# A change to a kernel

A Trainium2 kernel in raw Bass. Each change is traced through the code before it is run; then its result is given, and at the end why.

## The inputs

From the reference program:

~~~python
kernel_name = 'mk_audio_tower_d2_tok_aud1d768_r4_a55e33'
~~~

The reference program's inputs, by name, type and shape:

~~~text
x: float32 [32, 40000]
L0_tok_mel_filters: float32 [40, 51]
L0_tok_dct: float32 [13, 40]
L0_tok_w_proj: float32 [13, 192]
L0_tok_b_proj: float32 [192]
L0_attn_proj_w: float32 [192, 192]
L0_attn_proj_b: float32 [192]
L0_ffn_router_w: float32 [8, 192]
L0_ffn_router_b: float32 [8]
L0_ffn_expert_w: float32 [8, 192, 192]
L0_ffn_expert_b: float32 [8, 192]
L1_attn_Wk: float32 [192, 192]
L1_attn_Wq: float32 [192, 192]
L1_attn_Wv: float32 [192, 192]
L1_ffn_enc_w: float32 [192, 64]
L1_ffn_enc_b: float32 [64]
L1_ffn_sw_w: float32 [64, 8]
L1_ffn_sw_b: float32 [8]
L1_ffn_w1: float32 [8, 192, 64]
L1_ffn_b1: float32 [8, 64]
L1_ffn_w2: float32 [8, 64, 192]
L1_ffn_b2: float32 [8, 192]
~~~

## The kernel

This version passes the check below. Parts that the changes do not touch are left out, as marked.

~~~python
from contextlib import ExitStack
import concourse.bass as bass
from concourse import mybir
# ... lines 4 to 10 stand in the diff
FRAME, HOP = 100, 160
TOKENS = 1 + (AUDIO - FRAME) // HOP
T = TOKENS // 2
BINS = FRAME // 2 + 1
MEL, MFCC = 40, 13
C = 192
CH = C // 2
QUERIES = 64
# ... lines 19 to 24 stand in the diff
FIRST_LOOPED = 8
END_LOOPED = CLIPS
def tower(nc, x, dft, ident, iota, expert_rows, mel_w, dct_w, embed_w, attn_w, attn_b,
          router_w, expert_w, wq, wk, wv, enc_w, switch_w, w1, w2, b2, out):
    frames = x.rearrange("b (t p n) -> b p t n", t=2, n=HOP)
    out_tokens = out.rearrange("b (t p) c -> b p t c", t=2)
    with ExitStack() as ctx:
        def sb(name, shape, dt=F32):
            return ctx.enter_context(nc.sbuf_tensor(name, shape, dt))
        def ps(name, shape, dt=F32):
            return ctx.enter_context(nc.psum_tensor(name, shape, dt))
        def sem(name):
            return ctx.enter_context(nc.semaphore(name))
        dft_sb = sb("dft_sb", [FRAME, 2 * BINS])
# ... lines 39 to 62 stand in the diff
        frame_sb = [sb(f"frame_sb{i}", [T, 2, FRAME]) for i in range(2)]
# ... lines 64 to 72 left out
        y0_t = sb("y0_t", [CH, 2, TOKENS])
        probs_b = sb("probs_b", [T, 2, QUERIES])
        rsum_b = sb("rsum_b", [QUERIES, 1])
# ... lines 76 to 82 stand in the diff
        top_exp = sb("top_exp", [T, 2, 8])
        exp_sum = sb("exp_sum", [T, 2])
        denom = sb("denom", [T, 2])
        denom1 = sb("denom1", [T, 2])
# ... lines 87 to 93 left out
        y2 = sb("y2", [T, 2, C])
        y2_sq = sb("y2_sq", [T, 2, C])
        clip_sums = sb("clip_sums", [T, 2, 2])
        clip_moments = sb("clip_moments", [128, 2])
        mean_sq = sb("mean_sq", [128, 1])
# ... lines 99 to 106 stand in the diff
        probs_t = sb("probs_t", [T, 2, TOKENS])
        sum_d = sb("sum_d", [T, 2])
# ... lines 109 to 124 stand in the diff
        bank_a = ps("bank_a", [128, 512])
        bank_b = ps("bank_b", [128, 512])
        bank_c = ps("bank_c", [128, 512])
        bank_d = ps("bank_d", [128, 512])
        bank_d2 = ps("bank_d2", [128, 512])
        bank_e = ps("bank_e", [128, 512])
        bank_x = [ps(f"bank_x{i}", [128, 512]) for i in range(2)]
        def halves(bank, rows, n):
# ... lines 133 to 138 stand in the diff
        s_stored = [sem(f"s_stored{i}") for i in range(2)]
        pe_frames, pe_dft, pe_mel, pe_embed = (sem(n) for n in ("pe_frames", "pe_dft", "pe_mel", "pe_embed"))
        pe_y0t, pe_scores_b, pe_mix_b, pe_proj_b = (sem(n) for n in ("pe_y0t", "pe_scores_b", "pe_mix_b", "pe_proj_b"))
        pe_y1t, pe_router, pe_expert = (sem(n) for n in ("pe_y1t", "pe_router", "pe_expert"))
        pe_clip, pe_y2t, pe_qk, pe_values, pe_scores_d, pe_probs_t, pe_mix_d = (
# ... lines 144 to 155 stand in the diff
        ve_moments = [sem(f"ve_moments{k}") for k in range(4)]
        ve_own = sem("ve_own")
        po_rdev = [sem(f"po_rdev{k}") for k in range(4)]
        po_shift2, po_h1, po_h2, po_clip_rdev, po_own = (
# ... lines 160 to 174 left out
        def settled(eng):
            eng.nop(nofuse=True)
        def old(b, back):
            return not isinstance(b, int) or b >= back
        LOADS_SP = [
            (ident_sb[:, :], ident), (dft_sb[:, :], dft), (mel_sb[:, :], mel_w), (dct_sb[:, :], dct_w),
# ... lines 181 to 203 stand in the diff
                    if old(a, 2):
                        sp.wait_ge(pe_frames, a - 1)
                    src = frames[a] if isinstance(a, int) else frames[bass.ds(a, 1)].rearrange(
# ... lines 207 to 218 left out
        def _(pool):
            pool.memset(log_eps[:, :], 1e-6)
            pool.memset(minus_half[:, :], -0.5)
            pool.memset(mean_w[:, :], 1.0 / (TOKENS * C))
# ... lines 223 to 232 stand in the diff
                pool.wait_ge(ve_moments[k], b + 1)
                settled(pool)
                pool.tensor_scalar(var_eps[k][:, :], moments[k][:, :, 1], EPS, None,
                                   ALU.add).then_inc(po_own, 1)
# ... lines 237 to 239 left out
            def step(j, par, clip):
# ... lines 241 to 250 left out
                if d is not None:
                    pool.wait_ge(ve_clip_var, d + 1)
                    settled(pool)
                    pool.tensor_scalar(clip_var_eps[:, :], clip_var[:, :], EPS, None,
                                       ALU.add).then_inc(po_own, 1)
# ... lines 256 to 262 stand in the diff
                    if old(b, 2):
# ... lines 264 to 282 left out
                if x_ is not None:
# ... lines 284 to 290 left out
                    pool.tensor_tensor(shift2[:, :], moments[2][:, :, 0], rdev[2][:, :],
                                       ALU.mult).then_inc(po_own, 1)
                    own = own + 1
                    pool.wait_ge(po_own, own)
                    settled(pool)
# ... lines 296 to 302 stand in the diff
                return j * total - sum(n * STAGES[s] for s, n in counts)
            run(pool, step)
        @block.scalar
# ... lines 306 to 316 stand in the diff
                    act.wait_ge(pe_frames, a + 1)
                    act.activation(frame_t[:, :], bank_a[0:FRAME, 0:TOKENS], ACT.Copy).then_inc(ac_frame_t, 1)
                if b is not None:
                    act.wait_ge(pe_y0t, b + 1)
                    act.activation(y0_t[:, :, :], halves(bank_b, CH, TOKENS), ACT.Copy).then_inc(ac_y0t, 1)
                if c is not None:
                    act.wait_ge(pe_y1t, c + 1)
# ... lines 324 to 337 stand in the diff
                                   bias=log_eps[0:MEL, :]).then_inc(ac_log, 1)
                if b is not None:
                    act.wait_ge(pe_scores_b, b + 1)
                    act.activation(probs_b[QUERIES:T, 0, :], bank_b[QUERIES:T, 0:QUERIES], ACT.Exp,
# ... lines 342 to 352 stand in the diff
                        act.activation(route_exp[:, t, :], best[:, t, :], ACT.Exp, bias=neg_best[:, t:t + 1],
# ... lines 354 to 362 stand in the diff
                    for t in range(2):
                        act.activation(probs_d[:, t, :], bank_d[0:T, t * TOKENS:(t + 1) * TOKENS], ACT.Exp,
                                       bias=neg_max[:, t:t + 1],
                                       accum_out=sum_d[:, t:t + 1]).then_inc(ac_probs_d, 1)
                if e is not None:
# ... lines 368 to 374 stand in the diff
                    act.wait_ge(po_shift2, x_ + 1)
                    if old(x_, 1):
                        act.wait_ge(pe_y2t, x_)
                    for t in range(2):
                        act.activation(y2[:, t, :], h2[xp][:, t, :], ACT.Identity, scale=rdev[2][:, t:t + 1],
                                       bias=shift2[:, t:t + 1], accum_out=clip_sums[:, t, 0:1])
                        last = act.activation(y2_sq[:, t, :], h2[xp][:, t, :], ACT.Square,
                                              scale=rdev[2][:, t:t + 1], bias=shift2[:, t:t + 1],
                                              accum_out=clip_sums[:, t, 1:2])
                    last.then_inc(ac_y2, 1)
            run(act, step)
        @block.tensor
        def _(pe):
# ... lines 388 to 418 stand in the diff
                cp = par
                if a is not None:
                    half_count = (a // 2 + 1) * 16 if isinstance(a, int) else (a + (2 - par)) * 8
                    pe.wait_ge(s_frames[par], half_count)
# ... lines 423 to 428 left out
                if b is not None:
# ... lines 430 to 432 left out
                    transposes(bank_b, y0[bp]).then_inc(pe_y0t, 1)
                if c is not None:
# ... lines 435 to 446 stand in the diff
                    pe.wait_ge(ac_y2, d + 1)
                    if old(d, 1):
                        pe.wait_ge(ve_h3, d)
                    for t in range(2):
# ... lines 451 to 476 stand in the diff
                    for t in range(2):
                        for k in range(2):
                            last = pe.matmul(bank_b[0:T, t * QUERIES:(t + 1) * QUERIES],
                                             y0_t[:, k, t * T:(t + 1) * T], y0_t[:, k, 0:QUERIES],
                                             start=(k == 0), stop=(k == 1))
# ... lines 482 to 510 stand in the diff
                    pe.wait_ge(ac_log, a + 1)
                    for t in range(2):
                        last = pe.matmul(halves(bank_a, T, C)[:, t, :], log_mel[:, t * T:(t + 1) * T],
                                         embed_sb[:, :], start=True, stop=True)
                    last.then_inc(pe_embed, 1)
# ... lines 516 to 522 stand in the diff
                    for i in range(3):
                        kk = QUERIES + (i == 0)
                        last = pe.matmul(bank_b[0:QUERIES, 0:C], mix_b[0:kk, i:C:3],
# ... lines 526 to 536 stand in the diff
                for g in range(2):
                    if e is not None:
                        if g == 0:
                            pe.wait_ge(ve_hot_t, e + 1)
# ... lines 541 to 543 left out
                            pe.wait_ge(ve_masked, 2 * e + 1)
# ... lines 545 to 559 stand in the diff
                        for k in range(2):
                            for t in range(2):
                                last = pe.transpose(bank_d[0:T, k * TOKENS + t * T:k * TOKENS + (t + 1) * T],
                                                    probs_d[:, t, k * T:(k + 1) * T], ident_sb[0:T, 0:T])
# ... lines 564 to 576 left out
                if e is not None:
                    pe.wait_ge(ve_masked, 2 * e + 2)
                    for t in range(2):
                        for n in range(4):
# ... lines 581 to 587 stand in the diff
            run(pe, step)
        @block.vector
# ... lines 590 to 595 stand in the diff
                dve.wait_ge(ve_own, own + 2)
                if old(b, 1):
                    dve.wait_ge(po_shift2 if k == 2 else po_rdev[k], b)
                settled(dve)
# ... lines 600 to 620 left out
            def step(j, par, clip):
# ... lines 622 to 629 left out
                if d is not None:
# ... lines 631 to 633 left out
                    dve.tensor_tensor(mean_sq[:, :], clip_moments[:, 0:1], clip_moments[:, 0:1],
                                      ALU.mult).then_inc(ve_own, 1)
                    dve.wait_ge(ve_own, own + 2)
                    dve.tensor_tensor(clip_var[:, :], clip_moments[:, 1:2], mean_sq[:, :],
# ... lines 638 to 649 stand in the diff
                    own = own + 4
                    dve.wait_ge(ve_own, own)
                    dve.tensor_tensor(pick_hot[:, :, :, :],
                                      iota_sb[0:T, :].unsqueeze(1).unsqueeze(1).to_broadcast([T, 2, 2, EXPERTS]),
# ... lines 654 to 656 left out
                if e is not None:
# ... lines 658 to 661 left out
                    dve.wait_ge(ve_own, own + 2)
                    dve.tensor_scalar(neg_best[:, :], best[:, :, 0], -1.0, None, ALU.mult).then_inc(ve_best, 1)
                    for t in range(2):
                        dve.max_index(best_at[:, t, :], best[:, t, :],
# ... lines 666 to 688 stand in the diff
                    dve.tensor_tensor(pick_w[:, :, :], top_exp[:, :, 0:2],
                                      rdenom[:, :].unsqueeze(2).to_broadcast([T, 2, 2]),
                                      ALU.mult).then_inc(ve_own, 1)
                    dve.wait_ge(ve_own, own + 4)
# ... lines 693 to 699 left out
                if b is not None:
                    dve.wait_ge(pe_mix_b, b + 1)
                    dve.reciprocal(rsum_b[:, :], bank_b[0:QUERIES, C:C + 1]).then_inc(ve_own, 1)
                    own = own + 1
                    dve.wait_ge(ve_own, own)
                    dve.tensor_scalar(mix_b[0:QUERIES, :], bank_b[0:QUERIES, 0:C], rsum_b[:, :], None,
# ... lines 706 to 713 stand in the diff
# ... lines 714 to 807 left out
    def rows(*parts):
        return np.concatenate([np.atleast_2d(p) for p in parts], axis=0)
# ... lines 810 to 851 left out
~~~

## The check

Each version is built for the chip and then run in the instruction-level simulator with its race detector on. The run must end, and the outputs must be finite and agree with the reference within bounds. A version can fail by a data race, a semaphore race, a deadlock, NaN or inf, wrong values, a read of memory that it has not written, or a refusal by the build. The simulator fills memory that was never written with NaN and refuses most reads of bytes that still belong to an earlier tile. The race detector takes semaphore waits and drains, with what follows from them, as order. Queue order serves between TensorE's matmuls and transposes, except in the row-tile case below; on another engine it does not order a compute instruction's write after an earlier compute instruction's read, whatever the distance. It also counts as data races, when nothing orders them, two engines on one PSUM bank and 32-partition quadrant, reads included; two matmuls from different row tiles of one tiling mode into one bank and quadrant; and two Pool instructions in which different Q7 cores both read or both write the same 16 partitions, the cores being counted from each operand's start partition. A wait on an engine's compute instruction covers its earlier compute instructions. Most reads of SBUF or PSUM bytes last written under another tensor's name are refused, padding included.

## Change 1, to the kernel above

~~~diff
--- before.py
+++ after.py
@@ -4,7 +4,7 @@
 ALU = mybir.AluOpType
 ACT = mybir.ActivationFunctionType
 F32 = mybir.dt.float32
-BF16 = mybir.dt.bfloat16
+F16 = mybir.dt.float16
 U32 = mybir.dt.uint32
 AX_X = mybir.AxisListType.X
 CLIPS, AUDIO = 32, 40000
@@ -19,6 +19,13 @@
 EXPERTS = 8
 HID = 64
 EPS = 1e-5
+KA = 128
+KB = C - KA
+BIAS_H, BIAS_L = 64, 96
+KG = BIAS_L + 1
+EXPERT_SCALE = 64.0
+HIDDEN_SCALE = 16.0
+VALUE_SCALE = 64.0
 PAIR = 2 * C
 STAGES = {"A": 0, "B": 1, "C": 2, "X": 3, "D": 4, "E": 5, "store": 6}
 LAST = STAGES["store"]
@@ -39,24 +46,33 @@
         ident_sb = sb("ident_sb", [128, 128])
         iota_sb = sb("iota_sb", [128, EXPERTS])
         rows_f = sb("rows_f", [EXPERTS, EXPERTS * HID])
-        rows_b = sb("rows_b", [EXPERTS, EXPERTS * HID], BF16)
+        rows_h = sb("rows_h", [EXPERTS, EXPERTS * HID], F16)
         mel_sb = sb("mel_sb", [2 * BINS, MEL])
         dct_sb = sb("dct_sb", [MFCC + 1, MEL + 1])
         embed_in = sb("embed_in", [MFCC + 1, C])
         embed_sb = sb("embed_sb", [MEL + 1, C])
         attn_sb = sb("attn_sb", [QUERIES + 1, 3, C])
-        router_sb = sb("router_sb", [CH + 1, 2, EXPERTS])
-        expert_sb = sb("expert_sb", [CH + 1, 2, EXPERTS * C])
+        router_f = sb("router_f", [128, 3, EXPERTS])
+        router_h = sb("router_h", [128, 4, EXPERTS], F16)
+        expert_f = sb("expert_f", [128, 3, EXPERTS * C])
+        expert_h = sb("expert_h", [128, 4, EXPERTS * C], F16)
+        w1_f = sb("w1_f", [128, 3, EXPERTS * HID])
+        w1_h = sb("w1_h", [128, 4, EXPERTS * HID], F16)
+        wv_f = sb("wv_f", [128, 2, C])
+        wv_h = sb("wv_h", [128, 4, C], F16)
+        qk_f = sb("qk_f", [128, 2, 256])
+        qk_h = sb("qk_h", [128, 4, 256], F16)
+        switch_f = sb("switch_f", [128, 3, EXPERTS])
+        switch_h = sb("switch_h", [128, 4, EXPERTS], F16)
         wq_sb = sb("wq_sb", [CH, 2, C])
         wk_sb = sb("wk_sb", [CH, 2, C])
-        qk_sb = sb("qk_sb", [CH, 2, C])
-        wv_sb = sb("wv_sb", [CH, 2, C])
         enc_sb = sb("enc_sb", [HID + 1, C + 1])
         switch_in = sb("switch_in", [HID + 1, EXPERTS])
-        switch_sb = sb("switch_sb", [CH + 1, 2, EXPERTS])
-        w1_sb = sb("w1_sb", [CH + 1, 2, EXPERTS * HID])
         w2_sb = sb("w2_sb", [128, 4, C])
-        b2_sb = sb("b2_sb", [EXPERTS, C])
+        b2_f = sb("b2_f", [72, C])
+        b2_part = [sb(f"b2_part{i}", [72, C], F16) for i in range(3)]
+        b2_rest = [sb(f"b2_rest{i}", [72, C]) for i in range(2)]
+        b2_h = sb("b2_h", [72, C], F16)
         mean_w = sb("mean_w", [T, 128])
         log_eps = sb("log_eps", [128, 1])
         minus_half = sb("minus_half", [128, 2])
@@ -76,7 +92,8 @@
         mix_b = sb("mix_b", [QUERIES + 1, C])
         h1 = [sb(f"h1_{i}", [T, 2, C]) for i in range(2)]
         y1 = sb("y1", [T, 2, C])
-        y1_t = [sb(f"y1_t{i}", [CH + 1, 2, TOKENS]) for i in range(2)]
+        y1_s = [sb(f"y1_s{i}", [128, 3, TOKENS], F16) for i in range(2)]
+        y1_g = [sb(f"y1_g{i}", [128, TOKENS], F16) for i in range(2)]
         top = sb("top", [T, 2, 8])
         top_at = sb("top_at", [T, 2, 8], U32)
         neg_top = sb("neg_top", [T, 2])
@@ -99,8 +116,12 @@
         clip_var = sb("clip_var", [128, 1])
         clip_var_eps = sb("clip_var_eps", [128, 1])
         clip_rdev = sb("clip_rdev", [128, 1])
-        xn_t = sb("xn_t", [CH, 2, TOKENS])
-        qk_t = sb("qk_t", [CH, 2, TOKENS])
+        clip_mean = sb("clip_mean", [128, 1])
+        clip_shift = sb("clip_shift", [128, 1])
+        xn = sb("xn", [T, 2, C])
+        xn_s = sb("xn_s", [128, 3, TOKENS], F16)
+        qk_th = sb("qk_th", [128, 2, TOKENS], F16)
+        qk_tl = sb("qk_tl", [128, 2, TOKENS], F16)
         values = sb("values", [T, 2, C])
         neg_max = sb("neg_max", [T, 2])
         probs_d = sb("probs_d", [T, 2, TOKENS])
@@ -109,16 +130,16 @@
         rsum_d = sb("rsum_d", [T, 2])
         h3 = [sb(f"h3_{i}", [T, 2, C]) for i in range(2)]
         y3 = sb("y3", [T, 2, C])
-        y3_t = sb("y3_t", [CH + 1, 2, TOKENS])
+        y3_s = sb("y3_s", [128, 3, TOKENS], F16)
+        y3_g = sb("y3_g", [128, TOKENS], F16)
         best = sb("best", [T, 2, 8])
         best_at = sb("best_at", [T, 2, 8], U32)
         neg_best = sb("neg_best", [T, 2])
         route_exp = sb("route_exp", [T, 2, 8])
         route_sum = sb("route_sum", [T, 2])
         route_prob = sb("route_prob", [T, 2])
-        hot = sb("hot", [T, 2, EXPERTS])
-        hot_t = sb("hot_t", [EXPERTS, TOKENS])
-        hot_tb = sb("hot_tb", [EXPERTS, TOKENS], BF16)
+        hot = sb("hot", [T, 2, 96])
+        hot_t = sb("hot_t", [72, TOKENS], F16)
         act_h = sb("act_h", [128, 4, TOKENS])
         act_m = sb("act_m", [128, 4, TOKENS])
         out_sb = [sb(f"out_sb{i}", [T, 2, C]) for i in range(2)]
@@ -133,6 +154,10 @@
             return bank[0:rows, 0:2 * n].rearrange("p (t n) -> p t n", t=2)
         s_load = sem("s_load")
         s_ones = sem("s_ones")
+        s_high = sem("s_high")
+        s_split = sem("s_split")
+        s_b2 = sem("s_b2")
+        s_zero = sem("s_zero")
         s_fold = sem("s_fold")
         s_folded = sem("s_folded")
         s_frames = [sem(f"s_frames{i}") for i in range(2)]
@@ -144,12 +169,14 @@
             sem(n) for n in ("pe_clip", "pe_y2t", "pe_qk", "pe_values", "pe_scores_d", "pe_probs_t", "pe_mix_d"))
         pe_y3t, pe_switch, pe_hot_t, pe_mask, pe_hidden, pe_out = (
             sem(n) for n in ("pe_y3t", "pe_switch", "pe_hot_t", "pe_mask", "pe_hidden", "pe_out"))
-        ac_frame_t, ac_power, ac_log, ac_y0t, ac_probs_b, ac_y1t, ac_top_exp = (
-            sem(n) for n in ("ac_frame_t", "ac_power", "ac_log", "ac_y0t", "ac_probs_b", "ac_y1t", "ac_top_exp"))
-        ac_sums, ac_y2, ac_qk, ac_values, ac_probs_d, ac_y3t, ac_route_exp, ac_gelu = (
-            sem(n) for n in ("ac_sums", "ac_y2", "ac_qk", "ac_values", "ac_probs_d", "ac_y3t", "ac_route_exp", "ac_gelu"))
+        ac_frame_t, ac_power, ac_log, ac_y0t, ac_probs_b, ac_y1t, ac_y1g, ac_top_exp = (
+            sem(n) for n in ("ac_frame_t", "ac_power", "ac_log", "ac_y0t", "ac_probs_b", "ac_y1t", "ac_y1g", "ac_top_exp"))
+        ac_y2, ac_xn, ac_xnt, ac_qk, ac_values, ac_probs_d, ac_y3t, ac_y3g, ac_route_exp, ac_gelu = (
+            sem(n) for n in ("ac_y2", "ac_xn", "ac_xnt", "ac_qk", "ac_values", "ac_probs_d", "ac_y3t",
+                             "ac_y3g", "ac_route_exp", "ac_gelu"))
         ve_h0, ve_y0, ve_mix_b, ve_h1, ve_y1, ve_top, ve_mix_w, ve_pair, ve_combined = (
             sem(n) for n in ("ve_h0", "ve_y0", "ve_mix_b", "ve_h1", "ve_y1", "ve_top", "ve_mix_w", "ve_pair", "ve_combined"))
+        ve_y1s, ve_y3s, ve_qk = (sem(n) for n in ("ve_y1s", "ve_y3s", "ve_qk"))
         ve_clip_var, ve_xnt, ve_max_d, ve_probs_t, ve_h3, ve_y3, ve_best, ve_hot, ve_hot_t, ve_masked, ve_out = (
             sem(n) for n in ("ve_clip_var", "ve_xnt", "ve_max_d", "ve_probs_t", "ve_h3", "ve_y3", "ve_best", "ve_hot",
                              "ve_hot_t", "ve_masked", "ve_out"))
@@ -181,23 +208,28 @@
             (embed_in[:, :], embed_w), (iota_sb[:, :], iota), (rows_f[:, :], expert_rows),
             (attn_sb[0:QUERIES, :, :], attn_w.rearrange("(a q) o -> q a o", q=QUERIES)),
             (attn_sb[QUERIES:QUERIES + 1, 0, :], attn_b),
-            (router_sb[:, 0, :], router_w[0:CH + 1, :]),
-            (router_sb[:, 1, :], router_w[CH:C + 1, :]),
-            (enc_sb[:, :], enc_w), (switch_in[:, :], switch_w), (b2_sb[:, :], b2),
-            (expert_sb[0:CH, 0, :], expert_w[0:CH, :]),
-            (expert_sb[:, 1, :], expert_w[CH:C + 1, :]),
+            (enc_sb[:, :], enc_w), (switch_in[:, :], switch_w),
             (wq_sb[:, :, :], wq.rearrange("(t p) n -> p t n", t=2)),
             (wk_sb[:, :, :], wk.rearrange("(t p) n -> p t n", t=2)),
-            (wv_sb[:, :, :], wv.rearrange("(t p) n -> p t n", t=2)),
-            (w1_sb[0:CH, 0, :], w1[0:CH, :]),
-            (w1_sb[:, 1, :], w1[CH:C + 1, :]),
             (w2_sb[:, :, :], w2.rearrange("(t p) n -> p t n", t=4)),
         ]
+        for dst, src in ((router_f, router_w), (wv_f, wv), (w1_f, w1), (expert_f, expert_w)):
+            LOADS_SP += [(dst[:, 0, :], src[0:KA, :]), (dst[0:KB, 1, :], src[KA:C, :]),
+                         (dst[KB:128, 1, :], src[KA:C, :])]
+            if src.shape[0] > C:
+                LOADS_SP += [(dst[p:p + 1, 2, :], src[C:C + 1, :]) for p in (BIAS_H, BIAS_L)]
+        B2_LOADS = [(b2_f[p:p + EXPERTS, :], b2) for p in (0, 32, 64)]
         LOADED = 16 * len(LOADS_SP)
+        SPLITS = [(router_f, router_h, EXPERT_SCALE, True), (wv_f, wv_h, VALUE_SCALE, False),
+                  (w1_f, w1_h, HIDDEN_SCALE, True), (expert_f, expert_h, EXPERT_SCALE, True),
+                  (qk_f, qk_h, 1.0, False), (switch_f, switch_h, 1.0, True)]
         @block.sync
         def _(sp):
             for dst, src in LOADS_SP:
                 sp.dma_start(dst, src).then_inc(s_load, 16)
+            sp.wait_ge(s_zero, 1)
+            for dst, src in B2_LOADS:
+                sp.dma_start(dst, src).then_inc(s_b2, 16)
             def step(j, par, clip):
                 a, e = clip("A"), clip("store")
                 if a is not None:
@@ -223,10 +255,15 @@
             pool.memset(log_mel[:, :], 1.0)
             pool.memset(mix_b[:, :], 1.0)
             pool.memset(probs_b[:, :, :], 0.0)
-            pool.memset(y3_t[:, :, :], 1.0)
+            pool.memset(b2_f[:, :], 0.0).then_inc(s_zero, 1)
+            pool.memset(b2_h[:, :], 0.0)
+            pool.memset(hot[:, :, :], 0.0)
+            for parts in (router_h, expert_h, w1_h, switch_h):
+                pool.memset(parts[:, 3, :], 0.0)
             for i in range(2):
-                pool.memset(y1_t[i][:, :, :], 1.0)
                 pool.memset(y0[i][:, :, :], 1.0)
+            for g in (y1_g[0], y1_g[1], y3_g):
+                pool.memset(g[:, :], 0.0)
             pool.memset(neg_top[:, :], 0.0).then_inc(s_ones, 1)
             pool.wait_ge(s_ones, 1)
             def layernorm(k, b):
@@ -256,7 +293,16 @@
                     own = own + 1
                     pool.wait_ge(po_own, own)
                     pool.tensor_tensor(clip_rdev[:, :], clip_var_eps[:, :], minus_half[:, 0:1],
-                                       ALU.pow).then_inc(po_clip_rdev, 1)
+                                       ALU.pow).then_inc(po_own, 1)
+                    own = own + 1
+                    pool.wait_ge(po_own, own)
+                    pool.tensor_tensor(clip_mean[:, :], clip_moments[:, 0:1], clip_rdev[:, :],
+                                       ALU.mult).then_inc(po_own, 1)
+                    own = own + 1
+                    pool.wait_ge(po_own, own)
+                    settled(pool)
+                    pool.tensor_scalar(clip_shift[:, :], clip_mean[:, :], -1.0, None,
+                                       ALU.mult).then_inc(po_clip_rdev, 1)
                 if b is not None:
                     bp = (par + STAGES["B"]) % 2
                     pool.wait_ge(ve_y0, b + 1)
@@ -296,7 +342,7 @@
                     pool.tensor_scalar(shift2[:, :], shift2[:, :], -1.0, None,
                                        ALU.mult).then_inc(po_shift2, 1)
             def pool_own_before(clip, j):
-                counts = [("A", 1), ("B", 1), ("D", 2), ("X", 2)]
+                counts = [("A", 1), ("B", 1), ("D", 4), ("X", 2)]
                 if isinstance(j, int):
                     return sum(n * min(max(j - STAGES[s], 0), CLIPS) for s, n in counts)
                 total = sum(n for _, n in counts)
@@ -306,11 +352,25 @@
         def _(act):
             act.wait_ge(s_load, LOADED)
             act.wait_ge(s_ones, 1)
-            act.activation(rows_b[:, :], rows_f[:, :], ACT.Copy).then_inc(s_folded, 1)
+            act.activation(rows_h[:, :], rows_f[:, :], ACT.Copy).then_inc(s_folded, 1)
             act.wait_ge(s_fold, 1)
             act.activation(embed_sb[:, :], bank_a[0:MEL + 1, 0:C], ACT.Copy).then_inc(s_folded, 1)
-            act.activation(qk_sb[:, :, :], halves(bank_b, CH, C), ACT.Copy).then_inc(s_folded, 1)
-            act.activation(switch_sb[:, :, :], halves(bank_c, CH + 1, EXPERTS), ACT.Copy).then_inc(s_folded, 1)
+            for n, bank in ((0, bank_b), (1, bank_d)):
+                act.activation(qk_f[:, n, 0:C], bank[:, 0:C], ACT.Copy)
+                act.activation(qk_f[:, n, C:256], bank[:, KA:C], ACT.Copy).then_inc(s_folded, 1)
+            act.activation(switch_f[:, 0, :], bank_c[:, 0:EXPERTS], ACT.Copy)
+            act.activation(switch_f[:, 1, :], bank_c[:, EXPERTS:2 * EXPERTS], ACT.Copy)
+            for p in (BIAS_H, BIAS_L):
+                last = act.activation(switch_f[p:p + 1, 2, :], bank_e[p:p + 1, 0:EXPERTS], ACT.Copy)
+            last.then_inc(s_folded, 1)
+            act.wait_ge(s_folded, 5)
+            for full, parts, scale, bias in SPLITS:
+                act.activation(parts[:, 0, :], full[:, 0, :], ACT.Copy, scale=scale)
+                last = act.activation(parts[:, 2, :], full[:, 1, :], ACT.Copy, scale=scale)
+                if bias:
+                    for p in (BIAS_H, BIAS_L):
+                        last = act.activation(parts[p:p + 1, 3, :], full[p:p + 1, 2, :], ACT.Copy, scale=scale)
+                last.then_inc(s_high, 1)
             def step(j, par, clip):
                 a, b, c, x_, d, e = (clip(s) for s in "ABCXDE")
                 if a is not None:
@@ -324,14 +384,22 @@
                     if old(c, 2):
                         act.wait_ge(pe_expert, 8 * (c - 1))
                     cp = (par + STAGES["C"]) % 2
-                    act.activation(y1_t[cp][0:CH, :, :], halves(bank_c, CH, TOKENS),
-                                   ACT.Copy).then_inc(ac_y1t, 1)
+                    act.activation(y1_s[cp][:, 0:2, :], halves(bank_c, 128, TOKENS), ACT.Copy).then_inc(ac_y1t, 1)
+                    act.activation(y1_g[cp][0:KB, :], bank_c[KB:128, TOKENS:2 * TOKENS],
+                                   ACT.Copy).then_inc(ac_y1g, 1)
                 if e is not None:
                     act.wait_ge(pe_y3t, e + 1)
-                    act.activation(y3_t[0:CH, :, :], halves(bank_e, CH, TOKENS), ACT.Copy).then_inc(ac_y3t, 1)
+                    act.activation(y3_s[:, 0:2, :], halves(bank_e, 128, TOKENS), ACT.Copy).then_inc(ac_y3t, 1)
+                    act.activation(y3_g[0:KB, :], bank_e[KB:128, TOKENS:2 * TOKENS], ACT.Copy).then_inc(ac_y3g, 1)
                 if a is not None:
                     act.wait_ge(pe_dft, a + 1)
                     act.activation(power[:, :], bank_a[0:2 * BINS, 0:TOKENS], ACT.Square).then_inc(ac_power, 1)
+                if d is not None:
+                    act.wait_ge(po_clip_rdev, d + 1)
+                    for t in range(2):
+                        last = act.activation(xn[:, t, :], y2[:, t, :], ACT.Identity, scale=clip_rdev[0:T, :],
+                                              bias=clip_shift[0:T, :])
+                    last.then_inc(ac_xn, 1)
                 if a is not None:
                     act.wait_ge(pe_mel, a + 1)
                     act.activation(log_mel[0:MEL, :], bank_a[0:MEL, 0:TOKENS], ACT.Ln,
@@ -342,11 +410,14 @@
                                    scale=0.25)
                     act.activation(probs_b[:, 1, :], bank_b[0:T, QUERIES:2 * QUERIES], ACT.Exp,
                                    scale=0.25).then_inc(ac_probs_b, 1)
+                if d is not None:
+                    act.wait_ge(pe_y2t, d + 1)
+                    act.activation(xn_s[:, 0:2, :], halves(bank_d, 128, TOKENS), ACT.Copy).then_inc(ac_xnt, 1)
                 if c is not None:
                     act.wait_ge(ve_top, c + 1)
                     for t in range(2):
                         act.activation(top_exp[:, t, :], top[:, t, :], ACT.Exp, bias=neg_top[:, t:t + 1],
-                                       accum_out=exp_sum[:, t:t + 1]).then_inc(ac_top_exp, 1)
+                                       scale=1.0 / EXPERT_SCALE, accum_out=exp_sum[:, t:t + 1]).then_inc(ac_top_exp, 1)
                 if e is not None:
                     act.wait_ge(ve_best, e + 1)
                     for t in range(2):
@@ -354,9 +425,10 @@
                                        accum_out=route_sum[:, t:t + 1]).then_inc(ac_route_exp, 1)
                 if d is not None:
                     act.wait_ge(pe_qk, d + 1)
-                    act.activation(qk_t[:, :, :], halves(bank_d, CH, TOKENS), ACT.Copy).then_inc(ac_qk, 1)
+                    act.activation(qk_th[:, :, :], halves(bank_d, 128, TOKENS), ACT.Copy).then_inc(ac_qk, 1)
                     act.wait_ge(pe_values, d + 1)
-                    act.activation(values[:, :, :], halves(bank_d2, T, C), ACT.Copy).then_inc(ac_values, 1)
+                    act.activation(values[:, :, :], halves(bank_d2, T, C), ACT.Copy,
+                                   scale=1.0 / VALUE_SCALE).then_inc(ac_values, 1)
                     act.wait_ge(ve_max_d, d + 1)
                     if old(d, 1):
                         act.wait_ge(ve_h3, d)
@@ -368,7 +440,7 @@
                     for g in range(2):
                         act.wait_ge(pe_hidden, 2 * e + g + 1)
                         act.activation(act_h[:, 2 * g:2 * g + 2, :], halves(bank_c, 128, TOKENS),
-                                       ACT.Gelu).then_inc(ac_gelu, 1)
+                                       ACT.Gelu, scale=1.0 / HIDDEN_SCALE).then_inc(ac_gelu, 1)
                 if x_ is not None:
                     xp = (par + STAGES["X"]) % 2
                     act.wait_ge(ve_combined, 8 * x_ + 8)
@@ -388,31 +460,59 @@
             pe.wait_ge(s_load, LOADED)
             pe.wait_ge(s_ones, 1)
             pe.matmul(bank_a[0:MEL + 1, 0:C], dct_sb[:, :], embed_in[:, :], start=True, stop=True)
-            for m in range(2):
-                for k in range(2):
-                    pe.matmul(halves(bank_b, CH, C)[:, m, :], wq_sb[:, k, m * CH:(m + 1) * CH], wk_sb[:, k, :],
-                              start=(k == 0), stop=(k == 1))
-            pe.matmul(bank_c[0:CH + 1, 0:EXPERTS], enc_sb[:, 0:CH + 1], switch_in[:, :], start=True, stop=True)
-            pe.matmul(bank_c[0:CH + 1, EXPERTS:2 * EXPERTS], enc_sb[:, CH:C + 1], switch_in[:, :],
-                      start=True, stop=True).then_inc(s_fold, 1)
-            pe.wait_ge(s_folded, 4)
+            for bank, m0, m1 in ((bank_b, 0, KA), (bank_d, KA, C)):
+                for p in range(0, 128, m1 - m0):
+                    for k in range(2):
+                        pe.matmul(bank[p:p + m1 - m0, 0:C], wq_sb[:, k, m0:m1], wk_sb[:, k, :],
+                                  start=(k == 0), stop=(k == 1))
+            pe.matmul(bank_c[:, 0:EXPERTS], enc_sb[:, 0:KA], switch_in[:, :], start=True, stop=True)
+            for p in (0, KB):
+                pe.matmul(bank_c[p:p + KB, EXPERTS:2 * EXPERTS], enc_sb[:, KA:C], switch_in[:, :],
+                          start=True, stop=True)
+            last = pe.matmul(bank_e[:, 0:EXPERTS], enc_sb[:, C:C + 1].to_broadcast([HID + 1, 128]),
+                             switch_in[:, :], start=True, stop=True)
+            last.then_inc(s_fold, 1)
+            pe.wait_ge(s_folded, 5)
+            pe.wait_ge(s_split, len(SPLITS) + 1)
+            def passes(act_s, act_g, parts, cols, toks):
+                high, mixed, low = (act_s[:, n, toks] for n in range(3))
+                if act_g is None:
+                    last_act, kg = act_s[KB:128, 1, toks], slice(KB, 128)
+                else:
+                    last_act, kg = act_g[0:KG, toks], slice(0, KG)
+                return [(high, parts[:, 0, cols]), (high, parts[:, 1, cols]), (low, parts[:, 0, cols]),
+                        (mixed, parts[:, 2, cols]), (last_act, parts[kg, 3, cols])]
+            def token_major(out_ap, *operands):
+                five = passes(*operands)
+                for n, (a_, w_) in enumerate(five):
+                    last = pe.matmul(out_ap, a_, w_, start=(n == 0), stop=(n == len(five) - 1))
+                return last
+            def feature_major(out_ap, *operands):
+                five = passes(*operands)
+                for n, (a_, w_) in enumerate(five):
+                    last = pe.matmul(out_ap, w_, a_, start=(n == 0), stop=(n == len(five) - 1))
+                return last
+            def half(t):
+                return slice(t * T, (t + 1) * T)
+            def split_transposes(bank, src):
+                for t in range(2):
+                    pe.transpose(bank[:, t * T:(t + 1) * T], src[:, t, 0:KA], ident_sb[0:T, 0:T])
+                for t in range(2):
+                    last = pe.transpose(bank[:, TOKENS + t * T:TOKENS + (t + 1) * T],
+                                        src[:, t, KB:C], ident_sb[0:T, 0:T])
+                return last
             def transposes(bank, src):
                 for k in range(2):
                     for t in range(2):
                         last = pe.transpose(bank[0:CH, k * TOKENS + t * T:k * TOKENS + (t + 1) * T],
                                             src[:, t, k * CH:(k + 1) * CH], ident_sb[0:T, 0:T])
                 return last
-            def rows(half):
-                return CH + half
             def experts(x_, xp, g):
                 t, pair = g // 4, g % 4
                 if g >= 2 or old(x_, 1):
                     pe.wait_ge(ve_combined, 8 * x_ + g - 1)
-                for k in range(2):
-                    last = pe.matmul(bank_x[g % 2][0:T, 0:PAIR], y1_t[xp][0:rows(k), k, t * T:(t + 1) * T],
-                                     expert_sb[0:rows(k), k, pair * PAIR:(pair + 1) * PAIR],
-                                     start=(k == 0), stop=(k == 1))
-                last.then_inc(pe_expert, 1)
+                token_major(bank_x[g % 2][0:T, 0:PAIR], y1_s[xp], y1_g[xp], expert_h,
+                            slice(pair * PAIR, (pair + 1) * PAIR), half(t)).then_inc(pe_expert, 1)
             def step(j, par, clip):
                 a, b, c, x_, d, e = (clip(s) for s in "ABCXDE")
                 bp, xp, ep = ((par + STAGES[s]) % 2 for s in "BXE")
@@ -435,12 +535,12 @@
                     pe.wait_ge(ve_y1, c + 1)
                     if e is not None and old(e, 1):
                         pe.wait_ge(ac_gelu, 2 * e)
-                    transposes(bank_c, y1).then_inc(pe_y1t, 1)
+                    split_transposes(bank_c, y1).then_inc(pe_y1t, 1)
                 if e is not None:
                     pe.wait_ge(ve_y3, e + 1)
                     if old(e, 1):
                         pe.wait_ge(ve_out, e)
-                    transposes(bank_e, y3).then_inc(pe_y3t, 1)
+                    split_transposes(bank_e, y3).then_inc(pe_y3t, 1)
                 if x_ is not None:
                     experts(x_, xp, 0)
                 if d is not None:
@@ -451,26 +551,23 @@
                         last = pe.matmul(bank_d2[:, 0:2], mean_w[:, :], clip_sums[:, t, :],
                                          start=(t == 0), stop=(t == 1))
                     last.then_inc(pe_clip, 1)
-                    transposes(bank_d, y2).then_inc(pe_y2t, 1)
                 if a is not None:
                     pe.wait_ge(ac_frame_t, a + 1)
                     pe.matmul(bank_a[0:2 * BINS, 0:TOKENS], dft_sb[:, :], frame_t[:, :],
                               start=True, stop=True).then_inc(pe_dft, 1)
                 if c is not None:
-                    pe.wait_ge(ac_y1t, c + 1)
-                    for t in range(2):
-                        for k in range(2):
-                            last = pe.matmul(bank_c[0:T, t * EXPERTS:(t + 1) * EXPERTS],
-                                             y1_t[cp][0:rows(k), k, t * T:(t + 1) * T],
-                                             router_sb[0:rows(k), k, :], start=(k == 0), stop=(k == 1))
+                    pe.wait_ge(ac_y1g, c + 1)
+                    pe.wait_ge(ve_y1s, c + 1)
+                    for t in range(2):
+                        last = token_major(bank_c[0:T, t * EXPERTS:(t + 1) * EXPERTS], y1_s[cp], y1_g[cp],
+                                           router_h, slice(0, EXPERTS), half(t))
                     last.then_inc(pe_router, 1)
                 if e is not None:
-                    pe.wait_ge(ac_y3t, e + 1)
-                    for t in range(2):
-                        for k in range(2):
-                            last = pe.matmul(bank_e[0:T, t * EXPERTS:(t + 1) * EXPERTS],
-                                             y3_t[0:rows(k), k, t * T:(t + 1) * T],
-                                             switch_sb[0:rows(k), k, :], start=(k == 0), stop=(k == 1))
+                    pe.wait_ge(ac_y3g, e + 1)
+                    pe.wait_ge(ve_y3s, e + 1)
+                    for t in range(2):
+                        last = token_major(bank_e[0:T, t * EXPERTS:(t + 1) * EXPERTS], y3_s, y3_g,
+                                           switch_h, slice(0, EXPERTS), half(t))
                     last.then_inc(pe_switch, 1)
                 if b is not None:
                     pe.wait_ge(ac_y0t, b + 1)
@@ -482,29 +579,29 @@
                     last.then_inc(pe_scores_b, 1)
                 if x_ is not None:
                     experts(x_, xp, 1)
+                if d is not None:
+                    pe.wait_ge(ac_xn, d + 1)
+                    split_transposes(bank_d, xn).then_inc(pe_y2t, 1)
                 if a is not None:
                     pe.wait_ge(ac_power, a + 1)
                     pe.matmul(bank_a[0:MEL, 0:TOKENS], mel_sb[:, :], power[:, :],
                               start=True, stop=True).then_inc(pe_mel, 1)
-                if d is not None:
-                    pe.wait_ge(ve_xnt, d + 1)
-                    for m in range(2):
-                        for k in range(2):
-                            last = pe.matmul(halves(bank_d, CH, TOKENS)[:, m, :],
-                                             qk_sb[:, k, m * CH:(m + 1) * CH], xn_t[:, k, :],
-                                             start=(k == 0), stop=(k == 1))
-                    last.then_inc(pe_qk, 1)
-                    for t in range(2):
-                        for k in range(2):
-                            last = pe.matmul(halves(bank_d2, T, C)[:, t, :], xn_t[:, k, t * T:(t + 1) * T],
-                                             wv_sb[:, k, :], start=(k == 0), stop=(k == 1))
-                    last.then_inc(pe_values, 1)
                 if b is not None:
                     pe.wait_ge(ac_probs_b, b + 1)
                     for t in range(2):
                         last = pe.matmul(bank_b[0:QUERIES, 0:C + 1], probs_b[:, t, :], y0[bp][:, t, :],
                                          start=(t == 0), stop=(t == 1))
                     last.then_inc(pe_mix_b, 1)
+                if d is not None:
+                    pe.wait_ge(ve_xnt, d + 1)
+                    for m in range(2):
+                        last = feature_major(halves(bank_d, 128, TOKENS)[:, m, :], xn_s, None, qk_h,
+                                             slice(m * 128, (m + 1) * 128), slice(0, TOKENS))
+                    last.then_inc(pe_qk, 1)
+                    for t in range(2):
+                        last = token_major(halves(bank_d2, T, C)[:, t, :], xn_s, None, wv_h,
+                                           slice(0, C), half(t))
+                    last.then_inc(pe_values, 1)
                 if x_ is not None:
                     experts(x_, xp, 2)
                 if a is not None:
@@ -516,7 +613,7 @@
                 if e is not None:
                     pe.wait_ge(ve_hot, e + 1)
                     for t in range(2):
-                        last = pe.transpose(bank_e[0:EXPERTS, t * T:(t + 1) * T], hot[:, t, :], ident_sb[0:T, 0:T])
+                        last = pe.transpose(bank_e[0:72, t * T:(t + 1) * T], hot[:, t, 0:72], ident_sb[0:T, 0:T])
                     last.then_inc(pe_hot_t, 1)
                 if b is not None:
                     pe.wait_ge(ve_mix_b, b + 1)
@@ -526,11 +623,14 @@
                                          attn_sb[0:kk, i, :], start=(i == 0), stop=(i == 2))
                     last.then_inc(pe_proj_b, 1)
                 if d is not None:
-                    pe.wait_ge(ac_qk, d + 1)
-                    for t in range(2):
-                        for k in range(2):
-                            last = pe.matmul(halves(bank_d, T, TOKENS)[:, t, :], qk_t[:, k, t * T:(t + 1) * T],
-                                             xn_t[:, k, :], start=(k == 0), stop=(k == 1))
+                    pe.wait_ge(ve_qk, d + 1)
+                    for t in range(2):
+                        five = [(qk_th[:, 0, half(t)], xn_s[:, 0, :]), (qk_th[:, 0, half(t)], xn_s[:, 2, :]),
+                                (qk_tl[:, 0, half(t)], xn_s[:, 0, :]), (qk_th[:, 1, half(t)], xn_s[:, 1, :]),
+                                (qk_tl[KB:128, 1, half(t)], xn_s[KB:128, 1, :])]
+                        for n, (q_, k_) in enumerate(five):
+                            last = pe.matmul(halves(bank_d, T, TOKENS)[:, t, :], q_, k_,
+                                             start=(n == 0), stop=(n == len(five) - 1))
                     last.then_inc(pe_scores_d, 1)
                 if x_ is not None:
                     experts(x_, xp, 3)
@@ -545,15 +645,13 @@
                         for m in range(2):
                             n = 2 * g + m
                             last = pe.matmul(halves(bank_e, 128, TOKENS)[:, m, :],
-                                             rows_b[:, n * 128:(n + 1) * 128], hot_tb[:, :],
+                                             rows_h[:, n * 128:(n + 1) * 128], hot_t[0:EXPERTS, :],
                                              start=True, stop=True)
                         last.then_inc(pe_mask, 1)
                         for m in range(2):
                             n = 2 * g + m
-                            for k in range(2):
-                                last = pe.matmul(halves(bank_c, 128, TOKENS)[:, m, :],
-                                                 w1_sb[0:rows(k), k, n * 128:(n + 1) * 128],
-                                                 y3_t[0:rows(k), k, :], start=(k == 0), stop=(k == 1))
+                            last = feature_major(halves(bank_c, 128, TOKENS)[:, m, :], y3_s, y3_g, w1_h,
+                                                 slice(n * 128, (n + 1) * 128), slice(0, TOKENS))
                         last.then_inc(pe_hidden, 1)
                     if g == 0 and d is not None:
                         pe.wait_ge(ac_probs_d, 2 * d + 2)
@@ -581,7 +679,7 @@
                             pe.matmul(halves(bank_e, T, C)[:, t, :], act_m[:, n, t * T:(t + 1) * T],
                                       w2_sb[:, n, :], start=(n == 0), stop=False)
                         last = pe.matmul(halves(bank_e, T, C)[:, t, :], hot_t[:, t * T:(t + 1) * T],
-                                         b2_sb[:, :], start=False, stop=True)
+                                         b2_h[:, :], start=False, stop=True)
                     last.then_inc(pe_out, 1)
                 if x_ is not None:
                     experts(x_, xp, 7)
@@ -590,6 +688,37 @@
         def _(dve):
             dve.wait_ge(s_load, LOADED)
             dve.wait_ge(s_ones, 1)
+            for g in (y1_g[0], y1_g[1], y3_g):
+                dve.memset(g[BIAS_H:BIAS_H + 1, :], 1.0)
+                dve.memset(g[BIAS_L:BIAS_L + 1, :], 1.0)
+            for n, (full, parts, scale, bias) in enumerate(SPLITS):
+                dve.wait_ge(s_high, n + 1)
+                dve.scalar_tensor_tensor(parts[:, 1, :], full[:, 0, :], scale, parts[:, 0, :],
+                                         ALU.mult, ALU.subtract)
+                low = slice(0, KB) if bias else slice(KB, 128)
+                last = dve.scalar_tensor_tensor(parts[low, 3, :], full[low, 1, :], scale, parts[low, 2, :],
+                                                ALU.mult, ALU.subtract)
+                if bias:
+                    row = slice(BIAS_L, BIAS_L + 1)
+                    last = dve.scalar_tensor_tensor(parts[row, 3, :], full[row, 2, :], scale, parts[row, 3, :],
+                                                    ALU.mult, ALU.subtract)
+                last.then_inc(s_split, 1)
+            dve.wait_ge(s_b2, 16 * len(B2_LOADS))
+            left = b2_f
+            for i in range(3):
+                dve.tensor_copy(b2_part[i][:, :], left[:, :]).then_inc(s_b2, 1)
+                dve.wait_ge(s_b2, 16 * len(B2_LOADS) + 2 * i + 1)
+                last = dve.tensor_copy(b2_h[32 * i:32 * i + EXPERTS, :], b2_part[i][32 * i:32 * i + EXPERTS, :])
+                if i < 2:
+                    dve.tensor_tensor(b2_rest[i][:, :], left[:, :], b2_part[i][:, :],
+                                      ALU.subtract).then_inc(s_b2, 1)
+                    dve.wait_ge(s_b2, 16 * len(B2_LOADS) + 2 * i + 2)
+                    left = b2_rest[i]
+            last.then_inc(s_split, 1)
+            def low_parts(bank, parts):
+                dve.tensor_tensor(parts[:, 2, :], bank[:, 0:TOKENS], parts[:, 0, :], ALU.subtract)
+                return dve.tensor_tensor(parts[0:KB, 1, :], bank[KB:128, TOKENS:2 * TOKENS],
+                                         parts[KB:128, 1, :], ALU.subtract)
             def statistics(k, src, b, own):
                 for t in range(2):
                     dve.bn_stats(stats[k][:, t, :], src[:, t, :]).then_inc(ve_own, 1)
@@ -638,12 +767,19 @@
                                       ALU.subtract).then_inc(ve_clip_var, 1)
                     own = own + 2
                 if c is not None:
+                    dve.wait_ge(ac_y1t, c + 1)
+                    low_parts(bank_c, y1_s[par]).then_inc(ve_y1s, 1)
+                if e is not None:
+                    dve.wait_ge(ac_y3t, e + 1)
+                    low_parts(bank_e, y3_s).then_inc(ve_y3s, 1)
+                if c is not None:
                     dve.wait_ge(pe_router, c + 1)
                     settled(dve)
                     for t in range(2):
                         dve.max(top[:, t, :], bank_c[0:T, t * EXPERTS:(t + 1) * EXPERTS]).then_inc(ve_own, 1)
                     dve.wait_ge(ve_own, own + 2)
-                    dve.tensor_scalar(neg_top[:, :], top[:, :, 0], -1.0, None, ALU.mult).then_inc(ve_top, 1)
+                    dve.tensor_scalar(neg_top[:, :], top[:, :, 0], -1.0 / EXPERT_SCALE, None,
+                                      ALU.mult).then_inc(ve_top, 1)
                     for t in range(2):
                         dve.max_index(top_at[:, t, :], top[:, t, :],
                                       bank_c[0:T, t * EXPERTS:(t + 1) * EXPERTS]).then_inc(ve_own, 1)
@@ -666,23 +802,22 @@
                                       bank_e[0:T, t * EXPERTS:(t + 1) * EXPERTS]).then_inc(ve_own, 1)
                     own = own + 4
                     dve.wait_ge(ve_own, own)
-                    dve.tensor_tensor(hot[:, :, :],
-                                      iota_sb[0:T, :].unsqueeze(1).to_broadcast([T, 2, EXPERTS]),
-                                      best_at[:, :, 0:1].to_broadcast([T, 2, EXPERTS]),
+                    dve.tensor_tensor(hot[:, :, :].rearrange("p t (i n) -> p t i n", i=3)[:, :, :, 0:EXPERTS],
+                                      iota_sb[0:T, :].unsqueeze(1).unsqueeze(1).to_broadcast([T, 2, 3, EXPERTS]),
+                                      best_at[:, :, 0:1].unsqueeze(3).to_broadcast([T, 2, 3, EXPERTS]),
                                       ALU.is_equal).then_inc(ve_hot, 1)
                 if x_ is not None:
                     combine(x_, xp, 1)
                 if d is not None:
-                    dve.wait_ge(pe_y2t, d + 1)
-                    dve.wait_ge(po_clip_rdev, d + 1)
-                    dve.tensor_scalar(xn_t[:, :, :], halves(bank_d, CH, TOKENS), clip_moments[0:CH, 0:1],
-                                      clip_rdev[0:CH, 0:1], ALU.subtract, ALU.mult).then_inc(ve_xnt, 1)
+                    dve.wait_ge(ac_xnt, d + 1)
+                    low_parts(bank_d, xn_s).then_inc(ve_xnt, 1)
                 if c is not None:
                     dve.wait_ge(ac_top_exp, 2 * c + 2)
                     dve.scalar_tensor_tensor(denom[:, :], exp_sum[:, :], 1e-9, top_exp[:, :, 1],
                                              ALU.mult, ALU.add).then_inc(ve_own, 1)
                     dve.wait_ge(ve_own, own + 1)
-                    dve.tensor_tensor(denom1[:, :], denom[:, :], top_exp[:, :, 0], ALU.add).then_inc(ve_own, 1)
+                    dve.tensor_scalar(denom1[:, :], denom[:, :], 1.0, EXPERT_SCALE, ALU.add,
+                                      ALU.mult).then_inc(ve_own, 1)
                     dve.wait_ge(ve_own, own + 2)
                     dve.reciprocal(rdenom[:, :], denom1[:, :]).then_inc(ve_own, 1)
                     dve.wait_ge(ve_own, own + 3)
@@ -706,8 +841,11 @@
                                       ALU.mult).then_inc(ve_mix_b, 1)
                 if e is not None:
                     dve.wait_ge(pe_hot_t, e + 1)
-                    dve.tensor_copy(hot_tb[:, :], bank_e[0:EXPERTS, 0:TOKENS])
-                    dve.tensor_copy(hot_t[:, :], bank_e[0:EXPERTS, 0:TOKENS]).then_inc(ve_hot_t, 1)
+                    dve.tensor_copy(hot_t[:, :], bank_e[0:72, 0:TOKENS]).then_inc(ve_hot_t, 1)
+                if d is not None:
+                    dve.wait_ge(ac_qk, d + 1)
+                    dve.tensor_tensor(qk_tl[:, :, :], halves(bank_d, 128, TOKENS), qk_th[:, :, :],
+                                      ALU.subtract).then_inc(ve_qk, 1)
                 if x_ is not None:
                     combine(x_, xp, 2)
                 if a is not None:
~~~

### Trace

1. The diff, hunk by hunk.
- Constants: F16 replaces BF16. KA=128, KB=64, bias rows 64 and 96, KG=97, and scales are added.
- Tensors: `*_f`/`*_h` weight pairs, `y1_s`, `y1_g`, `y3_s`, `y3_g`, `xn`, `xn_s`, `qk_th`, `qk_tl`, `b2_*`, `hot` [T,2,96] and `hot_t` [72,TOKENS].
- Semaphores: `s_high`, `s_split`, `s_b2`, `s_zero`, `ac_y1g`, `ac_xn`, `ac_xnt`, `ac_y3g`, `ve_y1s`, `ve_y3s`, `ve_qk`.
- SP: duplicated row loads, and three b2 loads after `s_zero`.
- Pool: new memsets, and two more steps for `clip_shift`; the D count becomes 4.
- ACT: folded copies from bank_b, bank_d, bank_c, bank_e; high splits; copies of y1, y3, xn and qk; scaled exponentials.
- PE: folding into four banks, five-pass products, `split_transposes`, D transposes moved after `ac_xn`.
- DVE: weight splits, b2 splits, `low_parts`, changed route arithmetic, `hot` with three copies, `qk_tl`.

2. Shapes. TOKENS = 1 + 39900//160 = 250, T = 125. `halves(bank, 128, 250)` spans 500 fp32 columns, inside the 512 of a bank. `PAIR` = 384 and `halves(.., T, C)` = 384 fit. `hot` rearranges 96 into 3 by 32, and columns 0:8, 32:40, 64:72 receive the one-hot; a transpose of 0:72 gives 72 rows, matching `hot_t` and `b2_h`.

3. Is the split algebra whole? `split_transposes` puts features 0..127 in slot 0, and features 64..191 in slot 1. After ACT, rows 64:128 of slot 1 are high parts of features 128..191. `low_parts` writes rows 0:64 of slot 1 with the low parts of the same features. `parts[:, 2]` holds W rows 128..191 twice, so `mixed` gives low times high plus high times high. The last pass takes rows 0:97 of `y1_g` against slot 3: low W, bias high at 64, bias low at 96. Rows 65..95 are zeroed on both sides. For `act_g is None`, rows 64:128 of both are used, and `low` is `slice(KB, 128)` there. The products agree.

4. Setup counts. `s_folded`: rows 1, embed 2, qk 3 and 4, switch 5; both waits use 5. `s_high` reaches 6, one per entry of `SPLITS`. `s_split` gets 6 plus one for b2 = 7 = `len(SPLITS) + 1`. `s_b2` starts at 48 from DMA; DVE waits 48 before adding, then passes 49, 50, 51, 52, and ends at 53. No wait can be met by a different increment, since all DMA increments have landed at 48. `B2_LOADS` follow `s_zero`, which follows the memset of `b2_f`.

5. Could DVE's split race with ACT's next split? ACT works on the next entry's tensors, while DVE works on entry n after `s_high >= n+1`. The row at 96 is read and rewritten in place by DVE after ACT wrote it under that increment. The tensors are distinct, so this closes.

6. Operand rules. Partition starts used are 0, 32, 64 and 96. In `low_parts`, one input is PSUM and one SBUF, so the Trainium skill's PSUM page limit of one PSUM tensor input for VectorE is kept. Outputs in fp16 go to SBUF, not PSUM. The `scalar_tensor_tensor` pairs in setup start both SBUF inputs at the same partition.

7. D stage: after `ac_xnt`, DVE reads bank_d. ACT's next bank_d read waits `pe_qk`, whose matmuls wait `ve_xnt`. Its work between the two touches SBUF. After `ac_qk`, DVE reads bank_d for `qk_tl`; ACT meanwhile reads bank_d2, then waits `ve_max_d` before the Exp on bank_d. That max needs `pe_scores_d`, which needs `ve_qk`. Both are ordered.

8. C stage: does the same hold for bank_c? ACT has, with c = 0:
`act.activation(y1_s[cp][:, 0:2, :], halves(bank_c, 128, TOKENS), ACT.Copy).then_inc(ac_y1t, 1)`
followed at once by
`act.activation(y1_g[cp][0:KB, :], bank_c[KB:128, TOKENS:2 * TOKENS], ACT.Copy).then_inc(ac_y1g, 1)`.
DVE has `dve.wait_ge(ac_y1t, c + 1)` and then `low_parts(bank_c, y1_s[par])`. Its first instruction reads `bank[:, 0:TOKENS]` on all four quadrants, its second reads `bank[KB:128, TOKENS:2 * TOKENS]`.
With `ac_y1t` = 1 the first ACT copy is complete, but the second is not covered: its completion is `ac_y1g` = 1. The only printed wait on that is `pe.wait_ge(ac_y1g, c + 1)` on PE, and the PE work behind it also waits `ve_y1s`, which DVE raises after its reads. So no path leads from the second ACT copy to DVE's reads.

9. Is there a path the other way, from DVE's reads to ACT's second copy? ACT executes no wait between its two copies, and `ve_y1s` is waited on by PE. None exists. Both engines read bank_c, partitions 64..127, quadrants 2 and 3, with nothing between. The PSUM page of the Trainium skill states that read against read by ScalarE and VectorE on one bank and quadrant raises a collision, at other columns too. The check counts it as well.

10. Does a middle or last trip differ? At c = 15 the values are `ac_y1t >= 16` against the uncovered `ac_y1g` = 16, at c = 31 they are 32 and 32: the same gap. E repeats it: `ac_y3t` is raised by the `y3_s` copy, then ACT reads `bank_e[KB:128, ...]` for `y3_g` while DVE, past `ac_y3t`, runs `low_parts(bank_e, y3_s)`.

11. Remaining places. `clip_shift` follows `po_own` waits, and D adds 3 own increments beside `po_clip_rdev`: the first `var_eps`, rdev and mean. The constant says 4; `clip_var_eps`, `clip_rdev`, `clip_mean` are three on `po_own`. The old count of 2 covers `clip_var_eps` plus one more in passing code that printed only one on `po_own`, the other sitting in left-out lines (X's count of 2 includes layernorm's own `var_eps` in the same way, and D carries the fourth layernorm). So D moves 2 to 4, consistent with two added increments. Space growth is around 30 KiB; the total cannot be formed.

12. Forecast: the unordered ACT and DVE reads of bank_c in quadrants 2 and 3 are met on the first C clip, whatever the timing, since the detector works from order. No build refusal or stall appears before it. A data race by PSUM bank conflict is expected.

Verdict before the run: it fails with a data race (chance of passing: 4 in 100).

### Result

The version failed with a data race.

~~~text
PsumBankConflict: PSUM bank conflict (core 0): DVE READ(bank_c) and the earlier Activation READ(bank_c) both use PSUM bank 2, partitions 64-95, and nothing orders them: the earlier instruction is Activation instruction #43 and engine DVE is only synchronized with Activation instructions through #42.
Prior Instruction I-740 : ACT Activation out=[dt.float16@y1_g0_set:[[250, 64], [1, 250]]] in=[dt.float32@bank_c_set+33018:[[512, 64], [1, 250]], 0, 1, 0] func=ActivationFunctionType.Copy  update:S[ac_y1g]++1
Current Instruction I-3458 : DVE TensorTensor wait:S[ac_y1t]>=1 out=[dt.float16@y1_s0_set+500:[[750, 128], [1, 250]]] in=[dt.float32@bank_c_set:[[512, 128], [1, 250]], dt.float16@y1_s0_set:[[750, 128], [1, 250]]] op=AluOpType.subtract 
~~~

## Trying a fix

Step 8 of the trace found this fault. Activation #43 is the `y1_g` copy, I-740, raising `ac_y1g`; DVE I-3458 is the first `low_parts` read, ordered only through #42 by `ac_y1t` >= 1. The `ac_y3t` wait of step 10 has the same slip. DVE needs the later counts.

~~~diff
--- before.py
+++ after.py
@@ -768,8 +768,8 @@
                     own = own + 2
                 if c is not None:
-                    dve.wait_ge(ac_y1t, c + 1)
+                    dve.wait_ge(ac_y1g, c + 1)
                     low_parts(bank_c, y1_s[par]).then_inc(ve_y1s, 1)
                 if e is not None:
-                    dve.wait_ge(ac_y3t, e + 1)
+                    dve.wait_ge(ac_y3g, e + 1)
                     low_parts(bank_e, y3_s).then_inc(ve_y3s, 1)
                 if c is not None:
~~~

`ac_y1g` and `ac_y3g` are raised by the second ACT copies, and a wait on them covers the first copies too, so `low_parts` starts after both reads of its bank. ACT needs nothing from these DVE reads before either count, so no cycle arises, and each count rises by one a clip as before. No space is added. What remains is a second fault in so large a change: precision of the splits, SBUF space, or order in the left-out lines. Chance of passing: 77 in 100.

The patched version passed the check.

The pass confirms that waiting on `ac_y1g` and `ac_y3g` removes the bank conflict and that no second fault shows; it was not run on a chip. The patch cures the fault with the order needed. It gives up only the illegal overlap of the two engines' reads. No run tested the `bank_e` line alone. `ac_y1t` and `ac_y3t` are still raised, but no printed line waits on them now.

## Why change 1 failed

The rule that decides the case, from the check and from the PSUM page of the Trainium skill, is that two engines on one bank and quadrant conflict when nothing orders them, reads included and whatever the columns. Before the change ACT read `bank_c` once here, PE waited for that copy, and DVE's next read of the bank stood behind `pe_router`.

A chip would be harmed too if the two reads overlap: that page reports measured `PSUM_COLLISION` errors for a ScalarE read with a VectorE read, the colliding readers mostly getting wrong data.

The trace in hindsight. The forecast was right, by the right cause. Steps 8 and 9 decided it, and step 10 found the same gap on `bank_e`. Recounted and holding: T = 125, `s_b2` ending at 53, `s_split` at 7, and the five passes. Step 11 leans on left-out lines for the D count: the three printed `po_own` increments plus one likely from the fourth layernorm make 4, and the patched version passes with that count unchanged. Its pass also settles, in the simulator, the doubt about the split products.

To carry over. When a change adds a second PSUM read behind the one that carries a semaphore increment, check that each access by another engine to that bank and quadrant is ordered after the added read or before it, even if both engines only read. A wait on the earlier read's increment does not cover the later one.
